# A change to a kernel

A Trainium2 kernel in raw Bass. Each change is traced through the code before it is run; then its result is given, and at the end why.

## The inputs

From the reference program:

~~~python
kernel_name = 'mk_gnn_resnorm_d4_gnn_r8_03eb74'
~~~

The reference program's inputs, by name, type and shape:

~~~text
x: float32 [1250, 1024]
src: int32 [21250]
dst: int32 [21250]
edge_type_8: int32 [21250]
L0_gnn_W: float32 [1024, 1024]
L0_gnn_b: float32 [1024]
L1_gnn_W_self0: float32 [1024, 1024]
L1_gnn_W_neigh0: float32 [1024, 1024]
L1_gnn_b0: float32 [1024]
L1_gnn_W_self1: float32 [1024, 1024]
L1_gnn_W_neigh1: float32 [1024, 1024]
L1_gnn_b1: float32 [1024]
L2_gnn_rms_w: float32 [1024]
L2_gnn_W_down: float32 [1024, 256]
L2_gnn_Wl: float32 [256, 256]
L2_gnn_Wr: float32 [256, 256]
L2_gnn_att: float32 [4, 64]
L2_gnn_W_up: float32 [256, 1024]
L3_gnn_weight: float32 [8, 1024, 1024]
L3_gnn_root: float32 [1024, 1024]
L3_gnn_bias: float32 [1024]
L3_gnn_w_gate: float32 [2048, 1024]
L3_gnn_b_gate: float32 [1024]
~~~

## The kernel

This version passes the check below. Parts that the changes do not touch are left out, as marked.

~~~python
from contextlib import ExitStack
import concourse.bass as bass
from concourse import mybir
F32 = mybir.dt.float32
F32R = mybir.dt.float32r
F16 = mybir.dt.float16
I32 = mybir.dt.int32
ALU = mybir.AluOpType
ACT = mybir.ActivationFunctionType
AX = mybir.AxisListType
N = 1250
D = 1024
NT = 10
EP = 125
ET = 170
NREL = 8
ROWS = [128] * 9 + [98]
HW = [640, 610]
HC = [[(0, 384), (384, 256)], [(0, 384), (384, 226)]]
CH = [(0, 418), (418, 416), (834, 416)]
# ... lines 21 to 25 left out
XS = 1024.0
# ... lines 27 to 32 left out
class Queue:
# ... lines 34 to 36 left out
    def wait(self, tok):
        sem, v = tok
        if v > self.seen.get(sem, 0):
            self.seen[sem] = v
            self.items.append(lambda e: e.wait_ge(sem.h, v))
    def put(self, fn, deps, sem, k):
        last = {}
        for s, v in deps:
            last[s] = max(v, last.get(s, 0))
        for t in last.items():
            self.wait(t)
        if sem is None:
            self.items.append(fn)
            return None
        sem.n += k
        self.items.append(lambda e: fn(e).then_inc(sem.h, k))
        return (sem, sem.n)
# ... lines 54 to 60 stand in the diff
        def sem(name):
# ... lines 62 to 69 stand in the diff
        X1 = dram("X1", (N, D))
        X2 = dram("X2", (N, D))
# ... lines 72 to 77 stand in the diff
        P, V, A, G = sem("P"), sem("V"), sem("A"), sem("G")
        dmas = []
        def dsem(name):
            s = sem(name)
            dmas.append(s)
            return s
        def pe(fn, *deps):
            return PE.put(fn, deps, P, 1)
        def dv(fn, *deps, chain=True):
            if chain:
                DV.wait((V, V.n))
            return DV.put(fn, deps, V, 1)
        def ac(fn, *deps):
            return AC.put(fn, deps, A, 1)
        def pl(fn, *deps):
            return PL.put(fn, deps, G, 1)
        def dma(q, s, o, i, *deps, scattered=False):
            return q.put(lambda e: e.dma_start(o, i, allow_slow_non_contiguous=scattered), deps, s, 16)
        def barrier(also=()):
            for q in (PE, DV, AC, SP):
                for s in (P, V, A, *bar_dmas, *also):
                    q.wait((s, s.n))
        banks = [ctx.enter_context(nc.psum_tensor(f"ps{i}", [128, 512], F32)) for i in range(8)]
        free = [[] for _ in range(8)]
        turn = [0]
        def bank(n=8):
            b = turn[0] % n
            turn[0] += 1
            return b, banks[b]
        def mm(b, ap, pairs, *deps):
            for t in (*free[b], *deps):
                PE.wait(t)
            n = len(pairs)
            for q, (l, r) in enumerate(pairs):
                f = (lambda e, l=l, r=r, q=q: e.matmul(ap, l, r, start=(q == 0), stop=(q == n - 1)))
                tok = PE.put(f, (), P if q == n - 1 else None, 1)
            return tok
        ident = at("ident", [128, 128], F32, 0)
# ... lines 116 to 130 left out
        rw = at("rw", [128, 8], F32, 17.625)
        brel = at("brel", [128, 8], F32, 17.65625)
        bg = at("bg", [128, 8], F32, 17.6875)
# ... lines 134 to 139 left out
        mvb = at("mvb", [128, NT, 2], F32, 18.28125)
        rsd = at("rsd", [128, NT], F32, 18.375)
        vpe = at("vpe", [128, NT], F32, 18.4375)
        nmr = at("nmr", [128, NT], F32, 18.5)
        stb = at("stb", [128, NT, 4, 6], F32, 18.5625)
        O = 19.5
# ... lines 146 to 161 left out
        s_e = dsem("s_e")
        for n, a in enumerate((src, dst, ety)):
            t_e = dma(SP, s_e, ei[:, n, :], a.rearrange("(p t) -> p t", t=ET))
        s_z0 = [dsem(f"s_z0{i}") for i in range(3)]
# ... lines 166 to 168 left out
        s_w0 = dsem("s_w0")
        wt = at("wt", [128, 8, D], F32, O + 40)
# ... lines 171 to 173 left out
        s_bc = dsem("s_bc")
        t_b = dma(SP, s_bc, bc[:, :], b0.rearrange("(a n) -> a n", a=1).broadcast_to([128, D]))
        s_z1 = dsem("s_z1")
# ... lines 177 to 189 left out
        def dedupe(w, t0, n):
            for g in range(t0, t0 + n, 4):
                ts = list(range(g, min(g + 4, t0 + n)))
                b, ps = bank()
                for t in free[b]:
                    PE.wait(t)
# ... lines 196 to 228 left out
        s_t0 = [dsem(f"s_t0{i}") for i in range(3)]
# ... lines 230 to 234 left out
        bar_dmas = []
        yraw = at("yraw", [128, NT, D], F32, O)
        t_ones = dv(lambda e: e.memset(mvb[:, :, :], 1.0), chain=False)
        more = (None for q in range(5) for _ in dedupe(1, 34 * q, 34))
# ... lines 239 to 249 left out
        for _ in more:
# ... lines 251 to 253 left out
        s_sl = [dsem(f"s_sl{i}") for i in range(5)]
# ... lines 255 to 274 left out
        s_bd = dsem("s_bd")
        for k in range(NT):
            t_bd = dma(SP, s_bd, BD[128 * k:128 * k + ROWS[k], :], bp[0:ROWS[k], k, :].bitcast(F32), t_bp)
        pv = psd[:, 0:20].rearrange("p (i c) -> p i c", c=2)
        dv(lambda e: e.tensor_copy(deg[:, 0:9], pv[:, 0:9, 0]), t_d)
        free[bd] = [dv(lambda e: e.tensor_copy(deg[0:98, 9:10], pv[0:98, 9:10, 0]))]
        def rsqrt(y, v, t, deps=()):
# ... lines 282 to 287 left out
        def stats(i, j, v, deps):
            return dv(lambda e: e.bn_stats(stb[0:ROWS[i], i, j, :], v), *deps, chain=False)
        def aggregate(i, n):
            r = ROWS[i]
            return dv(lambda e: e.bn_aggr(mvb[0:r, i, :], stb[0:r, i, 0:n, :].rearrange("p a b -> p (a b)")))
        def rstd(i0, i1):
            dv(lambda e: e.tensor_scalar(out=vpe[:, i0:i1], in0=mvb[:, i0:i1, 1], scalar1=LN_EPS, scalar2=None, op0=ALU.add))
            rsqrt(rsd[:, i0:i1], vpe[:, i0:i1], nmr[:, i0:i1])
            return dv(lambda e: e.scalar_tensor_tensor(out=nmr[:, i0:i1], in0=mvb[:, i0:i1, 0], scalar=-1.0,
                                                       in1=rsd[:, i0:i1], op0=ALU.mult, op1=ALU.mult))
# ... lines 298 to 311 left out
        xT = at("xT", [128, 8, N], F32, O)
        xtl = at("xtl", [128, 8, N], F32R, O)
        xth = at("xth", [128, 8, N], F32R, O + 39.25)
        am = at("am", [128, NT, N], F32R, O + 78.5)
        zt = [at(f"zt{i}", [128, D], F32, kb) for i, kb in enumerate((3, 11.75, O + 128, O + 132))]
        s_xr = [dsem(f"s_xr{i}") for i in range(4)]
        s_xo = [dsem(f"s_xo{i}") for i in range(4)]
        def transpose_rows(i, tile, deps, split):
            r = ROWS[i]
            for h in range(2):
                b, ps = bank()
                for t in (*free[b], *deps):
                    PE.wait(t)
                for m in range(4):
                    k = 4 * h + m
                    f = (lambda e, k=k, m=m, ps=ps: e.transpose(
                        ps[:, 128 * m:128 * m + r], tile[0:r, 128 * k:128 * k + 128], ident[0:r, 0:r]))
                    tok = PE.put(f, (), P if m == 3 else None, 1)
                pv = ps[:, :].rearrange("p (m c) -> p m c", m=4)[:, :, 0:r]
                s = (slice(None), slice(4 * h, 4 * h + 4), slice(128 * i, 128 * i + r))
                if split:
                    t = ac(lambda e, pv=pv, s=s: e.activation(xth[s], pv, ACT.Copy), tok)
                    free[b] = [dv(lambda e, pv=pv, s=s: e.tensor_tensor(xtl[s], pv, xth[s].bitcast(F32), ALU.subtract),
                                  t, chain=False)]
                else:
                    free[b] = [ac(lambda e, pv=pv, s=s: e.activation(xT[s], pv, ACT.Copy), tok)]
            return tok
        def turn_counts(d):
            r = ROWS[d]
            for g in range(3):
                b, ps = bank()
                ks = list(range(4 * g, min(4 * g + 4, NT)))
                for t in free[b]:
                    PE.wait(t)
# ... lines 346 to 410 left out
        s_wp = [dsem(f"s_wp{i}") for i in range(2)]
        s_ho = [dsem(f"s_ho{i}") for i in range(5)]
        s_tx = [dsem(f"s_tx{i}") for i in range(5)]
        wp_used = [[t_bp_read[9], t_bd], [t_bp_read[9], t_bd]]
        wb_used = [[t_bp_read[5], t_bd], [t_bp_read[7], t_bd]]
# ... lines 416 to 465 left out
        for q in (DV, AC, SP):
            for t in (*stores, t_bd):
                q.wait(t)
        t_b = load_bias(bb0, t_x1)
        t_z1 = fill_counts(2)
        s_tr = dsem("s_tr")
# ... lines 472 to 474 left out
        s_em = dsem("s_em")
# ... lines 476 to 503 left out
        s_lt = [dsem(f"s_lt{i}") for i in range(NL)]
# ... lines 505 to 518 left out
        zl = [at(f"zl{i}", [128, D], F32, kb) for i, kb in enumerate(
            (11.75, O + 147.5, O + 151.5, O + 155.5, O + 159.5, O + 179.5, O + 183.5))]
        NZ = len(zl)
        s_zl = [dsem(f"s_zl{i}") for i in range(NZ)]
        s_x2 = [dsem(f"s_x2{i}") for i in range(NZ)]
        t_zl, t_x2, z_rows = {}, {}, {}
# ... lines 525 to 555 left out
        def norm_x2(i, t):
            r, a = ROWS[i], i % NZ
            t_x2[i] = ac(lambda e: e.activation(zl[a][0:r, :], zl[a][0:r, :], ACT.Identity, scale=rsd[0:r, i:i + 1],
                                                bias=nmr[0:r, i:i + 1]), t_rs[i], *t)
            t_st[i] = dma(AC, s_x2[a], X2[128 * i:128 * i + r, :], zl[a][0:r, :], t_x2[i])
# ... lines 561 to 573 stand in the diff
        dma(SP, s_wd, rw[:, :], rmsw.rearrange("(k p) -> p k", p=128), scattered=True)
        dma(SP, s_wd, wd[:, :, :], wdown.rearrange("(k p) n -> p k n", p=128), t_l1)
        dma(SP, s_wd, wlr[:, 0, :, :], wl.rearrange("(k p) n -> p k n", p=128))
        dma(SP, s_wd, wlr[:, 1, :, :], wr.rearrange("(k p) n -> p k n", p=128))
        t_wd = dma(SP, s_wd, atb[:, :],
                   att.rearrange("h d -> (h d)").rearrange("(a n) -> a n", a=1).broadcast_to([128, 256]), t_l1)
        dv(lambda e: e.tensor_tensor(t10[:, :], rsd[:, :], rsd[:, :], ALU.mult))
# ... lines 581 to 590 stand in the diff
                t = dma(SP, s_zl[a], zl[a][0:r, :], ZD[128 * n:128 * n + r, :], t_p, t_st[i], *z_rows[n])
# ... lines 592 to 602 stand in the diff
        t_kept = [t_st[i] for i in range(NT)]
        t_on = dv(lambda e: e.memset(xlx[:, :, :, 64:65], 1.0), t_p, *t_kept)
        s_xl = dsem("s_xl")
        for i in range(NT):
# ... lines 607 to 614 left out
            t0 = dv(lambda e, i=i, r=r, ps=ps: e.tensor_scalar(
# ... lines 616 to 629 left out
        for i0, i1, r in ((0, 9, 128), (9, 10, 98)):
            t_ed = diag_logits(dv, zg, zh, ed, atb, xlx, xrn, i0, i1, r, t_wd)
        s_ed = dsem("s_ed")
        diag = EM.rearrange("a (b h) -> (a b) h", h=4)
        for i in range(NT):
# ... lines 635 to 644 stand in the diff
        used = [[], []]
        LAG = 8
        def put_logits(t):
            PL.put(lambda e: e.indirect_dma_start(
# ... lines 649 to 654 stand in the diff
                tok = PL.put(lambda e, buf=buf, tab=tab, row=row, a=a, m=m, t=t: e.indirect_dma_start(
                    out=buf[a][:, m, :], out_offset=None, in_=tab,
                    in_offset=bass.IndirectOffsetOnAxis(ap=ei[:, row, t:t + 1], axis=0)),
                    (t_xl, *used[a]), s_g[a], 16)
            if m == NB - 1:
                last = logits(gl[a][:, :, :], gr[a][:, :, :],
                              ee[:, t - NB + 1:t + 1, :].rearrange("p m h -> p (m h)"), NB,
                              gl[a][:, :, :], gr[a][:, :, :], tok)
# ... lines 663 to 674 stand in the diff
        NPT = 11
        pt = [at(f"pt{i}", [128, 4, 128], F32, O + 128 + 2 * i) for i in range(NPT)]
        gn = at("gn", [128, NT, 256], F32, O + 160.25)
        gT = at("gT", [128, 2, N], F32, O + 170.25)
        wu = at("wu", [128, 2, D], F32, O + 180.25)
# ... lines 680 to 686 stand in the diff
        pturn = [0]
        parts_of, t_sum, t_gn = {}, {}, {}
# ... lines 689 to 694 left out
        s_nb = [dsem(f"s_nb{i}") for i in range(2)]
# ... lines 696 to 710 left out
        def turn_over(i, h):
            r, s = ROWS[i], (4 * i + h) % 6
            parts_of[i, h] = []
            for g in range(3):
                ks = list(range(4 * g, min(4 * g + 4, NT)))
                b, ps = bank(6)
                for t in (*free[b], t_exp[i, h]):
                    PE.wait(t)
# ... lines 719 to 724 left out
                for kk, rk in ([(ks, 128)] if g < 2 else [(ks[0:1], 128), (ks[1:2], 98)]):
                    m0 = kk[0] - ks[0]
                    pv = ps[0:rk, :].rearrange("p (m c) -> p m c", m=4)[:, m0:m0 + len(kk), 0:r]
# ... lines 728 to 743 left out
        def normalise(i):
            r, a, b = ROWS[i], i % 2, 6 + i % 2
            pv = banks[b][0:r, 0:260].rearrange("p (h c) -> p h c", h=4)
# ... lines 747 to 753 left out
        def turn_back(i):
            r = ROWS[i]
            b, ps = bank(6)
            for t in (*free[b], t_gn[i]):
                PE.wait(t)
            for k in range(2):
                f = (lambda e, k=k: e.transpose(
                    ps[:, 128 * k:128 * k + r], gn[0:r, i, 128 * k:128 * k + 128], ident[0:r, 0:r]))
                tok = PE.put(f, (), P if k == 1 else None, 1)
            free[b] = [ac(lambda e: e.activation(
# ... lines 764 to 769 stand in the diff
        exponentials(0, 1)
        heads = [(i, h) for i in range(NT) for h in range(4)]
        for g, (i, h) in enumerate(heads):
# ... lines 773 to 792 left out
        s_2l = dsem("s_2l")
        t_2l = [dma(SP, s_2l, z3[i][0:ROWS[i], :], X2[128 * i:128 * i + ROWS[i], :], *eb_used[0],
                    *(eb_used[1] if i > 3 else ())) for i in range(NT)][-1]
        bar_dmas = [*s_eb, s_wd]
        barrier()
        mh = at("mh", [128, 8, 640], F32R, O)
        ml = at("ml", [128, 8, 640], F32R, O + 20)
        xh = at("xh", [128, NT, D], F16, O + 40)
        xo = at("xo", [128, NT, D], F16, O + 60)
        a16 = [at(f"a16{i}", [128, NT, 640], F16, O + 80 + 12.5 * i) for i in range(2)]
# ... lines 803 to 851 stand in the diff
                b, ps = bank()
                c = slice(512 * j, 512 * j + 512)
                tok = mm(b, ps[0:r, :], [(gT[:, k, 128 * i:128 * i + r], wu[:, k, c]) for k in range(2)], t_gT, t_wu)
# ... lines 855 to 859 left out
            if i in (4, 9):
                t_rs = rstd(i - 4, i + 1)
                for q in range(i - 4, i + 1):
                    r = ROWS[q]
                    t1 = ac(lambda e, r=r, q=q: e.activation(z3[q][0:r, :], z3[q][0:r, :], ACT.Identity,
                                                             scale=rsd[0:r, q:q + 1], bias=nmr[0:r, q:q + 1]), t_rs)
                    t1 = ac(lambda e, r=r, q=q: e.mul(xh[0:r, q, :], z3[q][0:r, :], XS), t1)
# ... lines 867 to 872 stand in the diff
            t = dv(lambda e: e.tensor_tensor(ml[:, f, o0:o0 + cn], src_ap, mh[:, f, o0:o0 + cn].bitcast(F32),
                                             ALU.subtract), t, chain=False)
# ... lines 875 to 899 stand in the diff
            w_lo(n)
        def add_scaled(rel):
            def evac(o, c, c0, o0, cn, b, ps, tok):
                q = tmp_n[0] % 3
# ... lines 904 to 914 stand in the diff
                                                in_=a16[n % 2][:, :, 0:HW[halves[n][0]]].rearrange("p k d -> p d k"),
                                                axis=AX.X, op=ALU.add), t)
        t_as = total_counts(0, t_cnt)
        for n, (h, rel) in enumerate(halves):
            av = a16[n % 2]
# ... lines 920 to 933 left out
            for o in weigh(h, add_scaled(rel)):
                if n + 1 < len(halves):
                    if o < 5:
                        load_counts(n + 1, 2 * o)
# ... lines 938 to 948 stand in the diff
                for q, x in enumerate((xh, xo)):
                    PE.items.append(lambda e, m=m, i=i, r=r, q=q, x=x: e.matmul(
                        ps[:, 128 * m:128 * m + r], x[0:r, i, 128 * o:128 * o + 128], ident16[0:r, 0:r],
# ... lines 952 to 975 stand in the diff
                bx, px = bank()
                for t in free[bx]:
# ... lines 978 to 984 stand in the diff
                    op1=ALU.add), t, tx, chain=False)
                t3 = dv(lambda e: e.tensor_tensor(zz[q][:, 0:cn], zz[q][:, 0:cn], tmp[q][:, 0:cn], ALU.mult), t1, t2)
# ... lines 987 to 1029 stand in the diff
        @block.sync
        def _(e):
            SP.run(e)
        @block.tensor
        def _(e):
            PE.run(e)
        @block.vector
        def _(e):
            DV.run(e)
        @block.scalar
        def _(e):
            AC.run(e)
        @block.gpsimd
        def _(e):
            PL.run(e)
def diag_logits(dv, zg, zh, ed, atb, xlx, xrn, i0, i1, r, dep):
    for i in range(i0, i1):
        dv(lambda e, i=i: e.tensor_tensor(zg[0:r, i, :].rearrange("p (h d) -> p h d", h=4), xlx[0:r, i, :, 0:64],
                                          xrn[0:r, i, :].rearrange("p (h d) -> p h d", h=4), ALU.add), dep)
        dv(lambda e, i=i: e.scalar_tensor_tensor(out=zh[0:r, i, :], in0=zg[0:r, i, :], scalar=0.2, in1=zg[0:r, i, :],
                                                 op0=ALU.mult, op1=ALU.max))
        dv(lambda e, i=i: e.tensor_tensor(zg[0:r, i, :], zh[0:r, i, :], atb[0:r, :], ALU.mult))
        t = dv(lambda e, i=i: e.tensor_reduce(out=ed[0:r, i, :], in_=zg[0:r, i, :].rearrange("p (h d) -> p h d", h=4),
                                              axis=AX.X, op=ALU.add))
# ... lines 1054 to 1060 stand in the diff
    import concourse.bacc as bacc
    from concourse.bass_utils import run_bass_kernel_spmd
# ... lines 1063 to 1070 stand in the diff
            a = a[0] if len(a) == 1 else a
        a = np.ascontiguousarray(a)
        arrays[f"in_{name}"] = a
        args.append(nc.dram_tensor(f"in_{name}", a.shape, mybir.dt.from_np(a.dtype), kind="ExternalInput").ap())
    args.append(nc.dram_tensor("out_0", (N, D), F32, kind="ExternalOutput").ap())
# ... lines 1076 to 1078 left out
~~~

## The check

Each version is built for the chip and then run in the instruction-level simulator with its race detector on. The run must end, and the outputs must be finite and agree with the reference within bounds. A version can fail by a data race, a semaphore race, a deadlock, NaN or inf, wrong values, a read of memory that it has not written, or a refusal by the build. The simulator fills memory that was never written with NaN and refuses most reads of bytes that still belong to an earlier tile. The race detector takes semaphore waits and drains, with what follows from them, as order. Queue order serves between TensorE's matmuls and transposes, except in the row-tile case below; on another engine it does not order a compute instruction's write after an earlier compute instruction's read, whatever the distance. It also counts as data races, when nothing orders them, two engines on one PSUM bank and 32-partition quadrant, reads included; two matmuls from different row tiles of one tiling mode into one bank and quadrant; and two Pool instructions in which different Q7 cores both read or both write the same 16 partitions, the cores being counted from each operand's start partition. A wait on an engine's compute instruction covers its earlier compute instructions. Most reads of SBUF or PSUM bytes last written under another tensor's name are refused, padding included.

## Change 1, to the kernel above

~~~diff
--- before.py
+++ after.py
@@ -54,7 +54,7 @@
     def run(self, e):
         for f in self.items:
             f(e)
-def program(nc, x, xt, src, dst, ety, w0, b0, ws0, wn0, bb0, ws1, wn1, bb1, rmsw, wdown, wl, wr, att, wup,
+def program(nc, x, xt, src, dst, ety, w0, b0, ws0, wn0, bb0, ws1, wn1, bb1, rmsw, wdown, wl, wr, att, wup, wupt,
             wrel, root, bias, wgate, bgate, out):
     ctx = ExitStack()
     with ctx:
@@ -62,8 +62,8 @@
             return Sem(ctx.enter_context(nc.semaphore(name)))
         def at(name, shape, dt, kb):
             return nc.alloc_sbuf_tensor_at(name, shape, dt, offset=BASE + int(kb * KB))
-        def dram(name, shape):
-            return nc.dram_tensor(name, shape, F32, kind="Internal").ap()
+        def dram(name, shape, dt=F32):
+            return nc.dram_tensor(name, shape, dt, kind="Internal").ap()
         T0 = [dram(f"T0_{i}", (TPAD, N)) for i in range(3)]
         TR = dram("TR", (RPAD, N))
         EM = dram("EM", (TPAD, N * 4))
@@ -72,6 +72,9 @@
         HD = dram("HD", (N, D))
         ZD = dram("ZD", (N, D))
         BD = dram("BD", (N, N))
+        XW = dram("XW", (2, 8, 128, N))
+        WW = dram("WW", (2, 8, 128, 2, 2, 128))
+        GD = dram("GD", (2, 128, 2, 2, 640))
         XL = dram("XL", (N, 256))
         XR = dram("XR", (N, 256))
         PE, DV, AC, PL, SP = Queue(), Queue(), Queue(), Queue(), Queue()
@@ -561,13 +564,14 @@
         t_rs, t_st = {}, {}
         wd = at("wd", [128, 8, 256], F32, O + 127.5)
         wlr = at("wlr", [128, 2, 2, 256], F32, O + 135.5)
-        xd = at("xd", [128, 2, N], F32, O + 40)
+        xd = at("xd", [128, 2, N], F32, O + 94.5)
+        wds = at("wds", [128, 2, 8, 256], F32R, O + 78.5)
         xlx = at("xlx", [128, NT, 4, 65], F32, O + 150)
         xrn = at("xrn", [128, NT, 256], F32, O + 160.25)
         atb = at("atb", [128, 256], F32, O + 171)
-        zg = at("zg", [128, NT, 256], F32, O)
-        zh = at("zh", [128, NT, 256], F32, O + 10)
-        ed = at("ed", [128, NT, 4], F32, O + 20)
+        zg = at("zg", [128, NT, 256], F32, O + 104.5)
+        zh = at("zh", [128, NT, 256], F32, O + 114.5)
+        ed = at("ed", [128, NT, 4], F32, O + 187.5)
         s_wd = dsem("s_wd")
         sage(ws1, wn1, first, turn_h, finish_outer)
         t_l1 = (P, P.n)
@@ -581,10 +585,11 @@
         dv(lambda e: e.tensor_tensor(t10[:, :], t10[:, :], mvb[:, :, 1], ALU.mult))
         dv(lambda e: e.tensor_scalar(out=vpe[:, :], in0=t10[:, :], scalar1=RMS_EPS, scalar2=None, op0=ALU.add))
         t_rms = rsqrt(rms[:, :], vpe[:, :], t10[:, :])
-        t_wd2 = dv(lambda e: e.tensor_tensor(wd[:, :, :], wd[:, :, :], rw[:, :, None].broadcast_to([128, 8, 256]), ALU.mult),
-                   t_wd)
+        t = dv(lambda e: e.tensor_tensor(wd[:, :, :], wd[:, :, :], rw[:, :, None].broadcast_to([128, 8, 256]), ALU.mult), t_wd)
+        t = ac(lambda e: e.activation(wds[:, 0, :, :], wd[:, :, :], ACT.Copy), t)
+        t_wd2 = dv(lambda e: e.tensor_tensor(wds[:, 1, :, :], wd[:, :, :], wds[:, 0, :, :].bitcast(F32), ALU.subtract), t)
         for i in range(NT):
-            t_p = transpose_rows(i, zl[i % NZ], [t_x2[i]], False)
+            t_p = transpose_rows(i, zl[i % NZ], [t_x2[i]], True)
             n = i + NZ
             if n < NT:
                 r, a = ROWS[n], n % NZ
@@ -592,11 +597,13 @@
                 norm_x2(n, (t,))
             if i in (3, 6, 9):
                 c0, cn = CH[i // 3 - 1]
-                t_xt = (A, A.n)
+                t_xt = (V, V.n)
                 for o in range(2):
                     b, ps = bank()
-                    tok = mm(b, ps[:, 0:cn], [(wd[:, k, 128 * o:128 * o + 128], xT[:, k, c0:c0 + cn]) for k in range(8)],
-                             t_wd2, t_xt)
+                    oo = slice(128 * o, 128 * o + 128)
+                    tok = mm(b, ps[:, 0:cn], [p for k in range(8) for p in (
+                        (wds[:, 0, k, oo], xth[:, k, c0:c0 + cn]), (wds[:, 0, k, oo], xtl[:, k, c0:c0 + cn]),
+                        (wds[:, 1, k, oo], xth[:, k, c0:c0 + cn]))], t_wd2, t_xt)
                     free[b] = [ac(lambda e, o=o, c0=c0, cn=cn, ps=ps: e.activation(
                         xd[:, o, c0:c0 + cn], ps[:, 0:cn], ACT.Copy), tok)]
         t_xd = (A, A.n)
@@ -635,10 +642,103 @@
             r = ROWS[i]
             a0 = 128 * i * (N + 1)
             t_dg = dma(AC, s_ed, diag[a0:a0 + (r - 1) * (N + 1) + 1:N + 1, :], ed[0:r, i, :], t_ed, t_em)
+        def weights(tiles, raw, parts, sems, raw_used, parts_used):
+            t_raw, t_hi, t_w = {}, {}, {}
+            def load(n):
+                if n < len(tiles):
+                    t_raw[n] = dma(SP, sems[n % 3], raw[n % 3][:, :, :], tiles[n], *raw_used[n % 3])
+            def hi(n):
+                if n < len(tiles):
+                    t_hi[n] = ac(lambda e: e.activation(parts[n % 3][:, 0, :, :], raw[n % 3][:, :, :], ACT.Copy),
+                                 t_raw[n], *parts_used[n % 3])
+            def lo(n):
+                if n < len(tiles):
+                    t_w[n] = dv(lambda e: e.tensor_tensor(parts[n % 3][:, 1, :, :], raw[n % 3][:, :, :],
+                                                          parts[n % 3][:, 0, :, :].bitcast(F32), ALU.subtract),
+                                t_hi[n], chain=False)
+                    raw_used[n % 3] = [t_w[n]]
+            return load, hi, lo, t_w
+        wraw2 = [at(f"wraw2{i}", [128, 8, 128], F32, O + 172.25 + 4 * i) for i in range(3)]
+        whl2 = [at(f"whl2{i}", [128, 2, 8, 128], F32R, O + 78.5 + 8 * i) for i in range(3)]
+        wut = at("wut", [128, 8, 256], F32, O + 104.5)
+        wus = at("wus", [128, 2, 8, 256], F32R, O + 112.5)
+        ones = at("ones", [128, 128], F32, 0.5)
+        wmean = at("wmean", [128, 256], F32, 15.75)
+        xw_t = [at(f"xw_t{i}", [128, 418], F32, 1 + 1.65625 * i) for i in range(3)]
+        wa_t = at("wa_t", [128, 256], F32, 6)
+        wb_t = [at(f"wb_t{i}", [128, 2, 2, 128], F32R, 11.75 + 2 * i) for i in range(2)]
+        s_xw = [dsem(f"s_xw{i}") for i in range(3)]
+        s_ww = [dsem(f"s_ww{i}") for i in range(2)]
+        s_w2 = [dsem(f"s_w2{i}") for i in range(3)]
+        s_wut = dsem("s_wut")
+        dv(lambda e: e.memset(ones[:, :], 1.0))
+        t_early = [t_ed, (P, P.n), *t_kept]
+        tiles2 = [w[o] for w in (root, wgate[1]) for o in range(8)]
+        whl_used2 = [list(t_early) for _ in range(3)]
+        load2, hi2, lo2, t_w2 = weights(tiles2, wraw2, whl2, s_w2, [t_early] * 3, whl_used2)
+        tt_done = [(s, s.n) for s in (*s_ho, *s_tx)] + t_kept
+        t_wut = dma(SP, s_wut, wut[:, :, :], wupt, *t_early)
+        def meanwhile():
+            b, ps = bank()
+            tok = mm(b, ps[:, 0:256], [(ones[:, :], wut[:, k, :]) for k in range(8)], t_wut, (V, V.n))
+            free[b] = [dv(lambda e, ps=ps: e.tensor_scalar(out=wmean[:, :], in0=ps[:, 0:256], scalar1=1.0 / D, scalar2=None,
+                                                           op0=ALU.mult), tok, *tt_done, chain=False)]
+            t = dv(lambda e: e.tensor_tensor(wut[:, :, :], wut[:, :, :], wmean[:, None, :].broadcast_to([128, 8, 256]),
+                                             ALU.subtract))
+            t = ac(lambda e: e.activation(wus[:, 0, :, :], wut[:, :, :], ACT.Copy), t)
+            t_wus = dv(lambda e: e.tensor_tensor(wus[:, 1, :, :], wut[:, :, :], wus[:, 0, :, :].bitcast(F32), ALU.subtract), t)
+            for n in range(3):
+                load2(n)
+            for n in range(2):
+                hi2(n)
+                lo2(n)
+            xw_used = [tt_done] * 3
+            wa_used = list(tt_done)
+            wb_used = [tt_done] * 2
+            m = 0
+            yield
+            for n in range(16):
+                hi2(n + 2)
+                load2(n + 3)
+                w = whl2[n % 3]
+                b, ps = bank()
+                tok = mm(b, ps[:, 0:256], [p for k in range(8) for p in (
+                    (w[:, 0, k, :], wus[:, 0, k, :]), (w[:, 0, k, :], wus[:, 1, k, :]), (w[:, 1, k, :], wus[:, 0, k, :]))],
+                    t_w2[n], t_wus)
+                free[b] = [ac(lambda e, ps=ps: e.activation(wa_t[:, :], ps[:, 0:256], ACT.Copy), tok, *wa_used)]
+                t_wa = free[b][0]
+                for c0, cn in CH:
+                    a = m % 3
+                    m += 1
+                    b, ps = bank()
+                    tok = mm(b, ps[:, 0:cn], [p for k in range(8) for p in (
+                        (w[:, 0, k, :], xth[:, k, c0:c0 + cn]), (w[:, 0, k, :], xtl[:, k, c0:c0 + cn]),
+                        (w[:, 1, k, :], xth[:, k, c0:c0 + cn]))])
+                    free[b] = [ac(lambda e, ps=ps, a=a, cn=cn: e.activation(xw_t[a][:, 0:cn], ps[:, 0:cn], ACT.Copy),
+                                  tok, *xw_used[a])]
+                    xw_used[a] = [dma(AC, s_xw[a], XW[n // 8, n % 8, :, c0:c0 + cn], xw_t[a][:, 0:cn], free[b][0])]
+                b, ps = bank()
+                for t in (*free[b], t_wa):
+                    PE.wait(t)
+                for g in range(2):
+                    f = (lambda e, g=g, ps=ps: e.transpose(
+                        ps[:, 128 * g:128 * g + 128], wa_t[:, 128 * g:128 * g + 128], ident[:, :]))
+                    tok = PE.put(f, (), P if g else None, 1)
+                wa_used = [tok]
+                whl_used2[n % 3][:] = [tok]
+                a = n % 2
+                pv = ps[:, 0:256].rearrange("p (g c) -> p g c", g=2)
+                t = ac(lambda e, pv=pv, a=a: e.activation(wb_t[a][:, 0, :, :], pv, ACT.Copy), tok, *wb_used[a])
+                t = dv(lambda e, pv=pv, a=a: e.tensor_tensor(wb_t[a][:, 1, :, :], pv, wb_t[a][:, 0, :, :].bitcast(F32),
+                                                             ALU.subtract), t, *wb_used[a], chain=False)
+                free[b] = [t]
+                wb_used[a] = [dma(AC, s_ww[a], WW[n // 8, n % 8], wb_t[a][:, :, :, :].bitcast(F32), t)]
+                lo2(n + 2)
+                yield
         NB = 5
-        gl = [at(f"gl{i}", [EP, NB, 256], F32, O + 40 + 5 * i) for i in range(2)]
-        gr = [at(f"gr{i}", [EP, NB, 256], F32, O + 50 + 5 * i) for i in range(2)]
-        ee = at("ee", [EP, ET, 4], F32, O + 60)
+        gl = [at(f"gl{i}", [EP, NB, 256], F32, O + 129 + 5 * i) for i in range(2)]
+        gr = [at(f"gr{i}", [EP, NB, 256], F32, O + 139 + 5 * i) for i in range(2)]
+        ee = at("ee", [EP, ET, 4], F32, O + 184.5)
         s_g = [dsem(f"s_g{i}") for i in range(2)]
         s_sc = dsem("s_sc")
         t_ee = {}
@@ -649,6 +749,8 @@
                 out=diag, out_offset=bass.IndirectOffsetOnAxis(ap=adr[:, 0, t:t + 1], axis=0),
                 in_=ee[:, t, :], in_offset=None, bounds_check=TPAD * N - 1, oob_is_err=True),
                 (t_ee[t], t_dg, (s_sc, s_sc.n)), s_sc, 16)
+        other = meanwhile()
+        next(other)
         for t in range(ET):
             a, m = (t // NB) % 2, t % NB
             for buf, tab, row in ((gl, XL, 0), (gr, XR, 1)):
@@ -663,12 +765,13 @@
                 used[a] = [last]
                 for q in range(t - NB + 1, t + 1):
                     t_ee[q] = last
+                next(other, None)
             if t >= LAG:
                 put_logits(t - LAG)
         for t in range(ET - LAG, ET):
             put_logits(t)
         t_sc = (s_sc, s_sc.n)
-        bar_dmas = [s_wd, s_xl, s_ed, *s_g]
+        bar_dmas = [s_wd, s_xl, s_ed, *s_g, *s_xw, *s_ww]
         barrier()
         eb = [at(f"eb{i}", [128, N, 4], F32, O + 19.75 * i) for i in range(2)]
         pb = [at(f"pb{i}", [128, N], F32, O + 40 + 4.90625 * i) for i in range(6)]
@@ -680,7 +783,6 @@
         mx = at("mx", [128, 2, 4], F32, O + 69.5)
         rd = at("rd", [128, 2, 4], F32, O + 69.5625)
         s_eb = [dsem(f"s_eb{i}") for i in range(2)]
-        t_wu = dma(SP, s_wd, wu[:, :, :], wup.rearrange("(k p) n -> p k n", p=128))
         t_exp, t_eb, eb_used, t_max = {}, {}, [[], []], {}
         pt_used = [[] for _ in range(NPT)]
         pb_used = [[] for _ in range(6)]
@@ -764,6 +866,7 @@
                 gT[:, :, 128 * i:128 * i + r], ps[:, 0:256].rearrange("p (k c) -> p k c", k=2)[:, :, 0:r], ACT.Copy), tok)]
         load_logits(0)
         load_logits(1)
+        t_wu = dma(SP, s_wd, wu[:, :, :], wup.rearrange("(k p) n -> p k n", p=128), t_sc)
         for h in range(4):
             maxima(0, h)
         exponentials(0, 0)
@@ -803,49 +906,41 @@
         acc = at("acc", [128, 8, N], F32, O + 121)
         wraw = [at(f"wraw{i}", [128, 8, 128], F32, O + 160.25 + 4 * i) for i in range(3)]
         whl = [at(f"whl{i}", [128, 2, 8, 128], F32R, O + (105, 113, 172.25)[i]) for i in range(3)]
-        ar = [at(f"ar{i}", [128, 640], F32, 1 + 2.5 * i) for i in range(4)]
-        asum = at("asum", [128, 640], F32, O + 180.25)
-        ib = at("ib", [128, 640], F32, O + 182.75)
-        tmp = [at(f"tmp{i}", [128, 384], F32, 11 + 1.5 * i) for i in range(3)]
-        s_ar = [dsem(f"s_ar{i}") for i in range(4)]
+        NA = 3
+        ar = [at(f"ar{i}", [128, 640], F32, 1 + 2.5 * i) for i in range(NA)]
+        tmp = [at(f"tmp{i}", [128, 384], F32, 8.5 + 1.5 * i) for i in range(3)]
+        asum = at("asum", [128, 640], F32, 13)
+        ib = at("ib", [128, 640], F32, O + 180.25)
+        rsb = at("rsb", [128, N], F32, O + 182.75)
+        gs = at("gs", [128, 2, 2, 640], F32R, O + 92.5)
+        ws = [at(f"ws{i}", [128, 2, 2, 128], F32R, kb) for i, kb in enumerate((O + 102.5, 15.5, O + 168.25))]
+        s_ws = [dsem(f"s_ws{i}") for i in range(3)]
+        s_gd = dsem("s_gd")
+        s_acc = dsem("s_acc")
+        s_ar = [dsem(f"s_ar{i}") for i in range(NA)]
         s_wq = [dsem(f"s_wq{i}") for i in range(3)]
         s_br = dsem("s_br")
         dma(SP, s_br, brel[:, :], bias.rearrange("(k p) -> p k", p=128), scattered=True)
         t_br = dma(SP, s_br, bg[:, :], bgate.rearrange("(k p) -> p k", p=128), scattered=True)
-        ar_used = [[] for _ in range(4)]
+        ar_used = [[] for _ in range(NA)]
         a_free = [[], []]
         t_pad = [dv(lambda e, a=a: e.memset(a16[a][:, 9, :], 0.0), chain=False) for a in range(2)][-1]
         halves = [(h, rel) for rel in range(NREL) for h in range(2)]
         def load_counts(n, k):
-            (h, rel), q, rk = halves[n], (NT * n + k) % 4, ROWS[k]
+            (h, rel), q, rk = halves[n], (NT * n + k) % NA, ROWS[k]
             w = HW[h]
             t0 = dma(SP, s_ar[q], ar[q][0:rk, 0:w], TR[rel * N + 128 * k:rel * N + 128 * k + rk, 640 * h:640 * h + w],
                      t_tr, *ar_used[q])
             t = ac(lambda e: e.activation(a16[n % 2][0:rk, k, 0:w], ar[q][0:rk, 0:w], ACT.Copy), t0, t_pad, *a_free[n % 2])
             ar_used[q] = [t]
             return t
-        wlist = [wrel[rel, o] for h, rel in halves for o in range(8)]
-        wlist += [w[o] for _ in range(2) for w in (root, wgate[1], wgate[0]) for o in range(8)]
-        t_raw, t_hi, t_w = {}, {}, {}
+        wlist = [wrel[rel, o] for h, rel in halves for o in range(8)] + [wgate[0][o] for _ in range(2) for o in range(8)]
         raw_used = [[], [], []]
         whl_used = [[], [], []]
-        def w_load(n):
-            if n < len(wlist):
-                t_raw[n] = dma(SP, s_wq[n % 3], wraw[n % 3][:, :, :], wlist[n], *raw_used[n % 3])
-        def w_hi(n):
-            if n < len(wlist):
-                t_hi[n] = ac(lambda e: e.activation(whl[n % 3][:, 0, :, :], wraw[n % 3][:, :, :], ACT.Copy),
-                             t_raw[n], *whl_used[n % 3])
-        def w_lo(n):
-            if n < len(wlist):
-                t_w[n] = dv(lambda e: e.tensor_tensor(whl[n % 3][:, 1, :, :], wraw[n % 3][:, :, :],
-                                                      whl[n % 3][:, 0, :, :].bitcast(F32), ALU.subtract),
-                            t_hi[n], chain=False)
-                raw_used[n % 3] = [t_w[n]]
+        w_load, w_hi, w_lo, t_w = weights(wlist, wraw, whl, s_wq, raw_used, whl_used)
+        t_acc0 = dma(SP, s_acc, acc[:, :, :], XW[0].rearrange("o p n -> p o n"))
         for n in range(2):
             w_load(n)
-        ones = at("ones", [128, 128], F32, 0.5)
-        dv(lambda e: e.memset(ones[:, :], 1.0))
         for i in range(NT):
             r = ROWS[i]
             for j in range(2):
@@ -867,6 +962,53 @@
                     t_x3 = dv(lambda e, r=r, q=q: e.scalar_tensor_tensor(
                         out=xo[0:r, q, :], in0=z3[q][0:r, :], scalar=XS, in1=xh[0:r, q, :], op0=ALU.mult,
                         op1=ALU.subtract), t1, chain=False)
+        t_last = (P, P.n)
+        for g in range(3):
+            ks = list(range(4 * g, min(4 * g + 4, NT)))
+            b, ps = bank()
+            for m, i in enumerate(ks):
+                r = ROWS[i]
+                tok = mm(b, ps[:, 128 * m:128 * m + r], [(rsd[0:r, i:i + 1].broadcast_to([r, 128]), ident[0:r, 0:r])], t_rs)
+            w = sum(ROWS[i] for i in ks)
+            free[b] = [ac(lambda e, ps=ps, g=g, w=w: e.activation(rsb[:, 512 * g:512 * g + w], ps[:, 0:w], ACT.Copy), tok)]
+        t_rsb = free[b][0]
+        t_gs = dv(lambda e: e.tensor_tensor(gT[:, :, :], gT[:, :, :], rsb[:, None, :].broadcast_to([128, 2, N]), ALU.mult),
+                  t_rsb, chain=False)
+        t_xs = [pl(lambda e, o=o: e.tensor_tensor(acc[:, o, :], acc[:, o, :], rsb[:, :], ALU.mult), t_acc0, t_rsb)
+                for o in range(8)]
+        ws_n = [0]
+        ws_used = [[], [], [t_last]]
+        def load_ws(p, o):
+            n = ws_n[0] % 3
+            ws_n[0] += 1
+            return n, dma(PL, s_ws[n], ws[n][:, :, :, :], WW[p, o], *ws_used[n])
+        def up(n, o0, cn):
+            return [p for k in range(2) for p in ((ws[n][:, 0, k, :], gs[:, 0, k, o0:o0 + cn]),
+                                                  (ws[n][:, 0, k, :], gs[:, 1, k, o0:o0 + cn]),
+                                                  (ws[n][:, 1, k, :], gs[:, 0, k, o0:o0 + cn]))]
+        t_gd = ()
+        wsq = [load_ws(0, 0), load_ws(0, 1)]
+        for h in range(2):
+            hs = slice(640 * h, 640 * h + HW[h])
+            t = ac(lambda e, hs=hs, h=h: e.activation(gs[:, 0, :, 0:HW[h]], gT[:, :, hs], ACT.Copy), t_gs, (P, P.n), *t_gd)
+            t = dv(lambda e, hs=hs, h=h: e.tensor_tensor(gs[:, 1, :, 0:HW[h]], gT[:, :, hs],
+                                                         gs[:, 0, :, 0:HW[h]].bitcast(F32), ALU.subtract),
+                   t, (P, P.n), *t_gd, chain=False)
+            t_gd = (dma(SP, s_gd, GD[h, :, :, :, 0:HW[h]], gs[:, :, :, 0:HW[h]].bitcast(F32), t),)
+            for o in range(8):
+                n, t_ws = wsq.pop(0)
+                if 8 * h + o + 2 < 16:
+                    wsq.append(load_ws(0, (o + 2) % 8))
+                for o0, cn in HC[h]:
+                    b, ps = bank()
+                    tok = mm(b, ps[:, 0:cn], up(n, o0, cn), t_ws, t)
+                    av = acc[:, o, 640 * h + o0:640 * h + o0 + cn]
+                    free[b] = [dv(lambda e, ps=ps, o=o, cn=cn, av=av: e.scalar_tensor_tensor(
+                        out=av, in0=ps[:, 0:cn], scalar=brel[:, o:o + 1], in1=av, op0=ALU.add, op1=ALU.add),
+                        tok, t_xs[o], t_br, chain=False)]
+                ws_used[n] = [tok]
+        t_init = (P, P.n)
+        a_free[1] = [*t_gd, t_init]
         t_m = [[], []]
         def split_m(f, c, o0, cn, src_ap, *deps):
             t = ac(lambda e: e.activation(mh[:, f, o0:o0 + cn], src_ap, ACT.Copy), *deps)
@@ -875,25 +1017,27 @@
             t_m[c] = [t]
             return t
         step = [0]
-        def weigh(h, evac, *deps):
+        def weigh(h, evac, more=None, ready=None):
             for o in range(8):
                 n = step[0]
                 step[0] += 1
                 w_hi(n + 2)
-                w_load(n + 3) if n + 3 not in t_raw else None
+                w_load(n + 3)
                 hi, lo = whl[n % 3][:, 0], whl[n % 3][:, 1]
                 for c, (o0, cn) in enumerate(HC[h]):
                     b, ps = bank()
                     tok = mm(b, ps[:, 0:cn], [p for k in range(8) for p in (
                         (hi[:, k, :], mh[:, k, o0:o0 + cn]), (hi[:, k, :], ml[:, k, o0:o0 + cn]),
-                        (lo[:, k, :], mh[:, k, o0:o0 + cn]))], t_w[n], *t_m[c])
+                        (lo[:, k, :], mh[:, k, o0:o0 + cn]))] + (more(o, o0, cn) if more else []), t_w[n], *t_m[c],
+                        *(ready(o) if ready else ()))
                     evac(o, c, 640 * h + o0, o0, cn, b, ps, tok)
                 whl_used[n % 3] = [tok]
                 w_lo(n + 2)
                 yield o
         tmp_n = [0]
         t_acc = {}
-        raw_used[2] = [t_x3]
+        raw_used[2] = [t_gs, t_init]
+        whl_used[2] = [t_gs, *t_gd]
         w_load(2)
         for n in range(2):
             w_hi(n)
@@ -904,11 +1048,7 @@
                 tmp_n[0] += 1
                 t = dv(lambda e: e.tensor_tensor(tmp[q][:, 0:cn], ps[:, 0:cn], ib[:, o0:o0 + cn], ALU.mult), tok, chain=False)
                 free[b] = [t]
-                if rel == 0:
-                    dv(lambda e: e.tensor_scalar(out=acc[:, o, c0:c0 + cn], in0=tmp[q][:, 0:cn], scalar1=brel[:, o:o + 1],
-                                                 scalar2=None, op0=ALU.add), t, t_br, t_x3)
-                else:
-                    dv(lambda e: e.tensor_tensor(acc[:, o, c0:c0 + cn], tmp[q][:, 0:cn], acc[:, o, c0:c0 + cn], ALU.add), t)
+                dv(lambda e: e.tensor_tensor(acc[:, o, c0:c0 + cn], tmp[q][:, 0:cn], acc[:, o, c0:c0 + cn], ALU.add), t)
             return evac
         def total_counts(n, t):
             return dv(lambda e: e.tensor_reduce(out=asum[:, 0:HW[halves[n][0]]],
@@ -938,11 +1078,28 @@
                         t_cnt = load_counts(n + 1, 2 * o + 1)
                     if o == 6:
                         t_as = total_counts(n + 1, t_cnt)
-        zx = at("zx", [128, 8, 640], F32, O + 80)
-        zz = [at(f"zz{i}", [128, 384], F32, 1 + 1.5 * i) for i in range(3)]
-        on = [at(f"on{i}", [128, D], F32, O + 80 + 4 * i) for i in range(5)]
-        s_out = dsem("s_out")
-        t_out = ()
+        gs2 = at("gs2", [128, 2, 2, 640], F32R, O + 92.5)
+        on = [at(f"on{i}", [128, D], F32, O + 80 + 4 * i) for i in range(3)]
+        on_end = [at(f"on_end{i}", [128, D], F32, O + 4 * i) for i in range(5)]
+        zz = [at(f"zz{i}", [128, 384], F32, 13 + 1.5 * i) for i in range(3)]
+        xs = [at(f"xs{i}", [128, 640], F32, 1 + 2.5 * i) for i in range(3)]
+        ws = [at(f"wt{i}", [128, 2, 2, 128], F32R, O + (102.5, 180.25)[i]) for i in range(2)]
+        s_xs = [dsem(f"s_xs{i}") for i in range(3)]
+        s_out = [dsem(f"s_out{i}") for i in range(8)]
+        ws_used = [[(P, P.n), (V, V.n)] for _ in range(2)]
+        xs_used = [[(A, A.n)] for _ in range(3)]
+        gs_used = [(P, P.n)]
+        on_used = [[] for _ in range(3)]
+        gate_n = [0]
+        t_xw = {}
+        def gate_load(h, o):
+            n = gate_n[0]
+            gate_n[0] += 1
+            q, a, w = n % 2, n % 3, HW[h]
+            t0 = dma(PL, s_ws[q], ws[q][:, :, :, :], WW[1, o], *ws_used[q])
+            t1 = dma(SP, s_xs[a], xs[a][:, 0:w], XW[1, o, :, 640 * h:640 * h + w], *xs_used[a])
+            t_xw[h, o] = q, a, t0, pl(lambda e: e.tensor_tensor(xs[a][:, 0:w], xs[a][:, 0:w], rsb[:, 640 * h:640 * h + w],
+                                                               ALU.mult), t1)
         def x_turned(o, tiles, ps):
             for m, i in enumerate(tiles):
                 r = ROWS[i]
@@ -952,24 +1109,14 @@
                         start=(q == 0), stop=(q == 1))) if (m, q) != (len(tiles) - 1, 1) else None
             return PE.put(lambda e: e.matmul(ps[:, 128 * m:128 * m + r], x[0:r, i, 128 * o:128 * o + 128],
                                              ident16[0:r, 0:r], start=False, stop=True), (), P, 1)
+        prior = ()
         for h in range(2):
             tiles = [[5 * h, 5 * h + 1, 5 * h + 2], [5 * h + 3, 5 * h + 4]]
-            for f in range(8):
-                for c, (o0, cn) in enumerate(HC[h]):
-                    b, ps = bank()
-                    for t in free[b]:
-                        PE.wait(t)
-                    tok = x_turned(f, tiles[c], ps)
-                    free[b] = [split_m(f, c, o0, cn, ps[:, 0:cn], tok)]
-            def add_root(o, c, c0, o0, cn, b, ps, tok):
-                free[b] = [dv(lambda e: e.scalar_tensor_tensor(
-                    out=acc[:, o, c0:c0 + cn], in0=ps[:, 0:cn], scalar=1.0 / XS, in1=acc[:, o, c0:c0 + cn],
-                    op0=ALU.mult, op1=ALU.add), tok)]
-                t_acc[o, c] = free[b][0]
-            def keep_zx(o, c, c0, o0, cn, b, ps, tok):
-                free[b] = [dv(lambda e: e.tensor_scalar(
-                    out=zx[:, o, o0:o0 + cn], in0=ps[:, 0:cn], scalar1=1.0 / XS, scalar2=bg[:, o:o + 1],
-                    op0=ALU.mult, op1=ALU.add), tok, *t_out, t_br, chain=False)]
+            t_g2 = dma(PL, s_gd, gs2[:, :, :, 0:HW[h]], GD[h, :, :, :, 0:HW[h]], *gs_used)
+            gate_load(h, 0)
+            gate_load(h, 1)
+            def more(o, o0, cn):
+                return up(t_xw[h, o][0], o0, cn)
             def gate(o, c, c0, o0, cn, b, ps, tok):
                 q = tmp_n[0] % 3
                 tmp_n[0] += 1
@@ -978,7 +1125,12 @@
                     PE.wait(t)
                 tx = x_turned(o, tiles[c], px)
                 t = ac(lambda e: e.activation(tmp[q][:, 0:cn], acc[:, o, c0:c0 + cn], ACT.Tanh), (V, V.n))
-                t1 = dv(lambda e: e.tensor_tensor(zz[q][:, 0:cn], ps[:, 0:cn], zx[:, o, o0:o0 + cn], ALU.add), tok, chain=False)
+                xa = xs[t_xw[h, o][1]]
+                t1 = dv(lambda e: e.scalar_tensor_tensor(
+                    out=zz[q][:, 0:cn], in0=ps[:, 0:cn], scalar=bg[:, o:o + 1], in1=xa[:, o0:o0 + cn], op0=ALU.add,
+                    op1=ALU.add), tok, t_xw[h, o][3], chain=False)
+                xs_used[t_xw[h, o][1]] = [t1]
+                ws_used[t_xw[h, o][0]] = [tok]
                 free[b] = [t1]
                 t2 = dv(lambda e: e.scalar_tensor_tensor(
                     out=tmp[q][:, 0:cn], in0=px[:, 0:cn], scalar=-1.0 / XS, in1=tmp[q][:, 0:cn], op0=ALU.mult,
@@ -987,43 +1139,48 @@
                 free[bx] = [dv(lambda e: e.scalar_tensor_tensor(
                     out=acc[:, o, c0:c0 + cn], in0=px[:, 0:cn], scalar=2.0 / XS, in1=zz[q][:, 0:cn], op0=ALU.mult,
                     op1=ALU.add), t3)]
-            for o in weigh(h, add_root):
-                pass
-            for o in weigh(h, keep_zx):
-                pass
             for f in range(8):
                 for c, (o0, cn) in enumerate(HC[h]):
-                    split_m(f, c, o0, cn, acc[:, f, 640 * h + o0:640 * h + o0 + cn], t_acc[f, c], (P, P.n))
-            for o in weigh(h, gate):
-                pass
+                    split_m(f, c, o0, cn, acc[:, f, 640 * h + o0:640 * h + o0 + cn], (V, V.n), (P, P.n), *prior)
+            for o in weigh(h, gate, more=more, ready=lambda o: (t_xw[h, o][2], t_g2)):
+                if o + 2 < 8:
+                    gate_load(h, o + 2)
+            gs_used = [(P, P.n)]
             t_r = (V, V.n)
-            for m, i in enumerate(range(5 * h, 5 * h + 5)):
-                r = ROWS[i]
-                for j in range(2):
-                    b, ps = bank()
-                    for t in (*free[b], t_r):
-                        PE.wait(t)
-                    for q in range(4):
-                        f = (lambda e, q=q, j=j, ps=ps, i=i, r=r: e.transpose(
-                            ps[0:r, 128 * q:128 * q + 128], acc[:, 4 * j + q, 128 * i:128 * i + r], ident[:, :]))
-                        tok = PE.put(f, (), P if q == 3 else None, 1)
-                    t = ac(lambda e, j=j, ps=ps, r=r, m=m: e.activation(
-                        on[m][0:r, 512 * j:512 * j + 512], ps[0:r, :], ACT.Copy), tok, t_r)
-                    free[b] = [t]
-                    stats(i, j, on[m][0:r, 512 * j:512 * j + 512], (t,))
-                aggregate(i, 2)
-            t_rs = rstd(5 * h, 5 * h + 5)
-            for m, i in enumerate(range(5 * h, 5 * h + 5)):
-                r = ROWS[i]
-                if m % 2:
-                    t = ac(lambda e, r=r, i=i, m=m: e.activation(
-                        on[m][0:r, :], on[m][0:r, :], ACT.Identity, scale=rsd[0:r, i:i + 1], bias=nmr[0:r, i:i + 1]),
-                        t_rs, (A, A.n))
-                else:
-                    t = dv(lambda e, r=r, i=i, m=m: e.tensor_scalar(
-                        out=on[m][0:r, :], in0=on[m][0:r, :], scalar1=mvb[0:r, i, 0:1], scalar2=rsd[0:r, i:i + 1],
-                        op0=ALU.subtract, op1=ALU.mult), (A, A.n), chain=False)
-                t_out = (dma(SP, s_out, out[128 * i:128 * i + r, :], on[m][0:r, :], t),)
+            for batch in ((0, 1, 2), (3, 4)) if h == 0 else ((0, 1, 2, 3, 4),):
+                for m in batch:
+                    i = 5 * h + m
+                    r, to = ROWS[i], on[m % 3] if h == 0 else on_end[m]
+                    for j in range(2):
+                        b, ps = bank()
+                        for t in (*free[b], t_r):
+                            PE.wait(t)
+                        for q in range(4):
+                            f = (lambda e, q=q, j=j, ps=ps, i=i, r=r: e.transpose(
+                                ps[0:r, 128 * q:128 * q + 128], acc[:, 4 * j + q, 128 * i:128 * i + r], ident[:, :]))
+                            tok = PE.put(f, (), P if q == 3 else None, 1)
+                        t = ac(lambda e, j=j, ps=ps, r=r, to=to: e.activation(
+                            to[0:r, 512 * j:512 * j + 512], ps[0:r, :], ACT.Copy), tok, t_r, *(on_used[m % 3] if h == 0 else ()))
+                        free[b] = [t]
+                        stats(i, j, to[0:r, 512 * j:512 * j + 512], (t,))
+                    aggregate(i, 2)
+                t_rs = rstd(5 * h + batch[0], 5 * h + batch[-1] + 1)
+                for m in batch:
+                    i = 5 * h + m
+                    r, to = ROWS[i], on[m % 3] if h == 0 else on_end[m]
+                    if m % 2:
+                        t = ac(lambda e, r=r, i=i, to=to: e.activation(
+                            to[0:r, :], to[0:r, :], ACT.Identity, scale=rsd[0:r, i:i + 1], bias=nmr[0:r, i:i + 1]),
+                            t_rs, (A, A.n))
+                    else:
+                        t = dv(lambda e, r=r, i=i, to=to: e.tensor_scalar(
+                            out=to[0:r, :], in0=to[0:r, :], scalar1=mvb[0:r, i, 0:1], scalar2=rsd[0:r, i:i + 1],
+                            op0=ALU.subtract, op1=ALU.mult), (A, A.n), chain=False)
+                    n = m % 3 if h == 0 else 3 + m
+                    t = dma(SP, s_out[n], out[128 * i:128 * i + r, :], to[0:r, :], t)
+                    if h == 0:
+                        on_used[m % 3] = [t]
+            prior = ()
         for s in dmas:
             SP.wait((s, s.n))
         block = ctx.enter_context(nc.Block())
@@ -1054,7 +1211,7 @@
     return t
 _INS = ["x", "x_t", "src", "dst", "edge_type_8", "L0_gnn_W", "L0_gnn_b", "L1_gnn_W_self0", "L1_gnn_W_neigh0", "L1_gnn_b0",
         "L1_gnn_W_self1", "L1_gnn_W_neigh1", "L1_gnn_b1", "L2_gnn_rms_w", "L2_gnn_W_down", "L2_gnn_Wl", "L2_gnn_Wr",
-        "L2_gnn_att", "L2_gnn_W_up", "L3_gnn_weight", "L3_gnn_root", "L3_gnn_bias", "L3_gnn_w_gate", "L3_gnn_b_gate"]
+        "L2_gnn_att", "L2_gnn_W_up", "W_up_t", "L3_gnn_weight", "L3_gnn_root", "L3_gnn_bias", "L3_gnn_w_gate", "L3_gnn_b_gate"]
 _TILED = ("L1_gnn_W_self0", "L1_gnn_W_neigh0", "L1_gnn_W_self1", "L1_gnn_W_neigh1", "L3_gnn_weight", "L3_gnn_root", "L3_gnn_w_gate")
 def kernel(**inputs):
     import numpy as np
@@ -1063,8 +1220,8 @@
     nc = bacc.Bacc("TRN2", target_bir_lowering=False, num_devices=1)
     arrays, args = {}, []
     for name in _INS:
-        a = np.asarray(inputs["x" if name == "x_t" else name])
-        if name in ("x_t", "L0_gnn_W"):
+        a = np.asarray(inputs[{"x_t": "x", "W_up_t": "L2_gnn_W_up"}.get(name, name)])
+        if name in ("x_t", "L0_gnn_W", "W_up_t"):
             a = a.T.reshape(8, 128, -1).transpose(1, 0, 2)
         if name in _TILED:
             a = a.reshape(-1, 8, 128, 8, 128).transpose(0, 3, 2, 1, 4)
~~~

### Trace

1. Hunks, in order.
- Signature gains `wupt`; `dram` takes a dtype; DRAM `XW`, `WW`, `GD` are added.
- `xd`, `wds`, `zg`, `zh`, `ed` are placed anew. The down projection becomes a three-term F32R product from `wds`, `xth`, `xtl`.
- `weights` and the generator `meanwhile` are added, with buffers `wraw2`, `whl2`, `wut`, `wus`, `ones`, `wmean`, `xw_t`, `wa_t`, `wb_t` and their semaphores. `gl`, `gr`, `ee` move.
- `next(other)` interleaves it with the gathers; `bar_dmas` gains `s_xw`, `s_ww`; the `wu` load moves.
- Last layer: three `ar`; `asum`, `ib`, `tmp` move; `rsb`, `gs`, `ws` are new; `acc` starts from `XW[0]`.
- New block: `rsb`, scaled `gT`, `gs`, store to `GD`, products into `acc`.
- `weigh` gains `more` and `ready`; `rel == 0` is no longer special.
- Gate: `gs2`, `wt{i}`, `xs`, `on`, `on_end`; root and second-gate passes are removed; output is batched.
- Host: `W_up_t`.

2. Down projection. `wds` is 16384 bytes, O+78.5 to O+94.5; `xd` is 10000 bytes, up to O+104.27. Both lie in `am`. Is `am` still read? The `wd` load waits `t_l1`, the PE count after `sage`, and `wds` follows `t_wd`; `xd` is written after a later PE token. Closed. `t_xt = (V, V.n)` covers `xtl`, and each `xtl` waits for the ACT write of `xth`. CH[0] ends at column 418 and rows 0 to 3 give 512; at i=9 all 1250 are there.

3. Generator buffers. `wut` O+104.5 to 112.5, `wus` to 128.5, `gl` 129 to 139, `gr` to 149, `wraw2` 172.25 to 184.25, `ee` 184.5 to 187.16, `ed` from 187.5. They are disjoint. Old occupants `zg`, `zh`, `wd`, `zl` are covered by `t_early = [t_ed, (P, P.n), *t_kept]`. `gr` over `zl[1]` waits `t_xl`, whose data come after `t_on`, which waits `t_kept`. Low addresses have occupants in omitted lines, so their overlap is not judged.

4. Rotation in `meanwhile`. At n=0: `hi2(2)`, `load2(3)`; `raw_used[0]` is `[t_w[0]]` from `lo2(0)`. At n=1, `hi2(3)` overwrites slot 0 and waits `whl_used2[0] = [tok]` of n=0's transposes, which follow all of n=0's matmuls. At n=15, `hi2(17)` is out of range and skipped. There is one semaphore per buffer, so no DMA count is met by another in flight. `wb_t` waits its previous store on both ACT and DVE. Every wait names an instruction already emitted, so no cycle arises. F32 operands `ones` and `wut` go to PE and results to PSUM, with evacuation by ACT and DVE, as the Trainium skill's PSUM page requires.

5. Barrier and `wu`. `wu` at O+180.25 covers `ee`, read by the scatters; the moved load waits `t_sc`. `wraw2` readers are in A and V, covered by `barrier()`. Closed. `acc` from `XW[0]`: the XW stores are under `s_xw`, in the earlier barrier. Closed.

6. `rsb`. Stationary [r,128] broadcast times the identity gives rsd along columns: 512, 512, 226 columns, sum 1250. `gT` is scaled after `t_rsb`, which follows the last PE read of `gT`. In the new block Pool multiplies SBUF `acc` only. Algebra: X2 rows already have zero mean and `wmean` removes the mean of the up projection, so scaling by `rsd` gives the normalised row. Closed.

7. `gs` and `ws` against `a16`. `a16[1]` starts at O+80+12.5 = O+92.5, [10][640] F16 = 12800 bytes, ending at O+105. `gs` is 2\*2\*640\*4 = 10240 bytes, O+92.5 to O+102.5. `ws[0]` is 2048 bytes, O+102.5 to O+104.5. Does anything in `a16[1]` have to survive? `t_pad` writes `e.memset(a16[a][:, 9, :], 0.0)`: chunk 9 starts at 9\*1280 = 11520 bytes = 11.25 KiB, so O+103.75 to O+105. The overlap with `ws[0]` is O+103.75 to O+104.5, 768 bytes, columns 0 to 383 of chunk 9.

8. Which write is later? The memset is on DVE before `t_rs`. `load_ws(0, 0)` is a Pool DMA behind the `t_xs` instructions, which wait `t_rsb`, after PE's wait on `t_rs`, a later DVE instruction. The DMA is therefore ordered after the memset: no race, but it replaces the zeros on all 128 partitions with WW data.

9. Are they rewritten? `load_counts(1, 9)` writes `a16[1][0:98, 9, 0:610]` (ROWS[9]=98). Partitions 98 to 127 are not touched. The memset is issued once, before the `ws` loads, and the diff adds no second one. `a_free[1] = [*t_gd, t_init]` gives order only, not contents.

10. Who reads them? `total_counts(1, t_cnt)` reduces `a16[1][:, :, 0:610]` on all 128 partitions, chunk 9 included. On partitions 98 to 127, columns 0 to 383 hold bytes last written as `ws0`. The check refuses that read. Omitted lines 920 to 933 are old lines from a version whose single `t_pad` sufficed; the printed lines show no repair.

11. Could the second load into slot 0 matter? `ws_used[n] = [tok]` orders it after the matmuls; it only writes the same bytes again. The finding stands.

12. Gate phase. `ws` is rebound to the `wt{i}` tensors, and `up` looks up `ws` when called, so it reads those. Does it read `gs2` likewise? `t_g2 = dma(PL, s_gd, gs2[...])` writes under `gs2`, while `up` builds `gs[:, 0, k, o0:o0 + cn]`. No line binds `gs` to `gs2`. The addresses agree and `t_g2` is waited, so values would be right, but the bytes were last written under `gs2` and are read under `gs`: a second refused read, later.

13. Other last-layer places. `whl[2]` over `gT` waits `t_gs` and `t_gd`; `wraw[2]` over `gT` and `ws[2]` waits `t_init`, whose matmuls follow the last `gs` split. `xs` slots wait `t1` of their gate use: loads run two ahead over three slots. `wt` has two slots; `gate_load(h, o + 2)` comes after the yield, when `ws_used` holds tile o's last token. `on` reuse waits `on_used`. All closed.

14. Weighing. No race or cycle was found ahead of these. The first fault is met in `total_counts(1, ...)`: the zero pad of `a16[1]` was overwritten by `ws0`, on every schedule. The second is the `gs` read of `gs2` bytes. Both forecast a refused read of another tensor's bytes.

Verdict before the run: it reads memory that it has not written, or goes out of bounds (chance of passing: 4 in 100).

### Result

The version read memory that it had not written, or went out of bounds.

~~~text
RuntimeError: Attempt to read data for sbuf tensor a161_194 (id: 151) accessed memory that's potentially conflicting with
  - ws0_212 (line 64, 
~~~

## Trying a fix

Steps 7 to 10 found it: a161_194 (id 151) is `a16[1]`; ws0_212 is `ws[0]`; line 64 is the allocation in `at`, where the message is cut. The pad needs zeroing again after `t_init`. Step 12's `gs2` read under `gs` is mended too.

~~~diff
--- before.py
+++ after.py
@@ -983,5 +983,5 @@
             ws_n[0] += 1
             return n, dma(PL, s_ws[n], ws[n][:, :, :, :], WW[p, o], *ws_used[n])
-        def up(n, o0, cn):
+        def up(n, o0, cn, gs=gs):
             return [p for k in range(2) for p in ((ws[n][:, 0, k, :], gs[:, 0, k, o0:o0 + cn]),
                                                   (ws[n][:, 0, k, :], gs[:, 1, k, o0:o0 + cn]),
@@ -1010,4 +1010,5 @@
         t_init = (P, P.n)
         a_free[1] = [*t_gd, t_init]
+        t_pad = dv(lambda e: e.memset(a16[1][:, 9, :], 0.0), t_init)
         t_m = [[], []]
         def split_m(f, c, o0, cn, src_ap, *deps):
@@ -1117,5 +1118,5 @@
             gate_load(h, 1)
             def more(o, o0, cn):
-                return up(t_xw[h, o][0], o0, cn)
+                return up(t_xw[h, o][0], o0, cn, gs2)
             def gate(o, c, c0, o0, cn, b, ps, tok):
                 q = tmp_n[0] % 3
~~~

The new memset follows the last `ws[0]` matmul, and `load_counts` takes the new `t_pad`, so chunk 9 is `a16[1]`'s own before it is filled and reduced. `up` reads `gs2` in the gate, while the earlier lambdas keep `gs`. No space is added. The gate and output phases have not been reached yet, and a race or a wrong value may have been hidden there; the printed waits look sufficient. Chance of passing: 80 in 100.

The patched version stopped with an error in the simulator.

~~~text
RuntimeError: Attempt to update semaphore #183 s_gd in software dma but it must start at 0 and instead its value is 32
~~~

### A second try, on top of the first

The first fault is gone: the run got past the `a16[1]` pad, and another fault that it hid now shows. The message says that semaphore #183, `s_gd`, must start at 0 for a software DMA but holds 32. The two `GD` stores, `t_gd = (dma(SP, s_gd, ...),)` for `h` of 0 and 1, each add 16, which gives 32. The change then loads `gs2` with `dma(PL, s_gd, ...)`, the semaphore's first use by a DMA from the Pool queue, which the Trainium skill's DMA page calls software descriptor generation. The repair gives that load a semaphore of its own, starting at 0; the stores keep `s_gd`. Among the other printed semaphores, `s_ws`, `s_g` and `s_sc` are raised only from `PL`, so none mixes the two kinds.

~~~diff
--- before.py
+++ after.py
@@ -917,4 +917,5 @@
         s_ws = [dsem(f"s_ws{i}") for i in range(3)]
         s_gd = dsem("s_gd")
+        s_gl = dsem("s_gl")
         s_acc = dsem("s_acc")
         s_ar = [dsem(f"s_ar{i}") for i in range(NA)]
@@ -1114,5 +1115,5 @@
         for h in range(2):
             tiles = [[5 * h, 5 * h + 1, 5 * h + 2], [5 * h + 3, 5 * h + 4]]
-            t_g2 = dma(PL, s_gd, gs2[:, :, :, 0:HW[h]], GD[h, :, :, :, 0:HW[h]], *gs_used)
+            t_g2 = dma(PL, s_gl, gs2[:, :, :, 0:HW[h]], GD[h, :, :, :, 0:HW[h]], *gs_used)
             gate_load(h, 0)
             gate_load(h, 1)
~~~

`s_gl` starts at 0 and is raised only by the two `gs2` loads; the second waits for `gs_used`, after matmuls that waited for the first. The `GD` stores are still ordered before the loads, through `a_free[1]`, the counts and the PE count. One more semaphore is needed, and 183 leaves room below 256. The rest of the gate and the output batches are still unrun, so a later fault remains possible. Chance of passing: 84 in 100.

The patched version passed the check.

The pass shows that the check finds no further fault after the repadding and the separate `s_gl`; the patched version was not run on a chip. The second try's claim that no other semaphore mixes the two kinds rests in part on left-out lines, where several printed semaphores are used; the run met no other such refusal. The memset and `s_gl` cure their faults. Passing `gs2` to `up` changes only the tensor's name, since the addresses agree, and no run tested that hunk alone. The early memset of `a16[1]` stays, now redundant. The new one also waits for all earlier DVE work. Nothing of the change is given up.

## Why change 1 failed

The first rule is the check's: most reads of SBUF or PSUM bytes last written under another tensor's name are refused. Before the change no `ws` or `gs` lay over `a16[1]`, so one early memset lasted.

The second rule is in the printed message: a semaphore must be at 0 when a software DMA first updates it; the Trainium skill's page "DMA: Bandwidth & Descriptors" words it for DMA semaphores in general: dedicate one, and it must be 0 at first DMA use. Here the Pool queue's software DMA took over a semaphore that stores from `SP` had already raised.

On a chip the lost padding would do harm too: by the printed code, weight bytes replace zeros in the sum that forms `asum`. How far that reaches the output rests on left-out lines and was not run.

The trace in hindsight. Steps 7 to 10 decided the first fault and hold. Step 10 relied in part on left-out lines 920 to 933 containing no second memset; the result settles that. The cut message does not name the reading instruction; that it is `total_counts(1, t_cnt)` is taken from the printed code. Step 3 left the low addresses unjudged, and its claim about `t_xl` rests on left-out lines.

The trace missed the mixed use of `s_gd`: step 12 quoted `t_g2 = dma(PL, s_gd, gs2[...])` and looked at the tensor's name, its address and the wait, but not at the earlier use of the semaphore. Step 14 is therefore wrong to make the `gs` read the second fault, because the load that the simulator refused comes before any such read. That read was never run unmended: the first try mended it before a run reached it.

To carry over. When a temporary tile is laid inside a buffer whose padding is cleared once, compute which padding bytes it covers and, if any of them are read again as padding, check that a clear comes after its last use and before the next such read; partial row writes do not restore the padding. Check too that each semaphore of a Pool-queue DMA stands at 0 when the first such DMA uses it.
